# A change to a kernel

A Trainium2 kernel in raw Bass. Each change is traced through the code before it is run; then its result is given, and at the end why.

## The inputs

From the reference program:

~~~python
kernel_name = 'mk_flamingo_gated_d1_seqx_r4_a84ed0'
~~~

The reference program's inputs, by name, type and shape:

~~~text
x: float32 [1, 2048, 256]
ctx_768: float32 [1, 1601, 192]
g_xattn: float32 [1]
g_ffn: float32 [1]
L0_xattn_Wq: float32 [256, 256]
L0_xattn_bq: float32 [256]
L0_xattn_Wk: float32 [192, 256]
L0_xattn_bk: float32 [256]
L0_xattn_Wv: float32 [192, 256]
L0_xattn_bv: float32 [256]
L0_xattn_W1: float32 [256, 512]
L0_xattn_b1: float32 [512]
L0_xattn_W2: float32 [512, 256]
L0_xattn_b2: float32 [256]
L0_ffn_Wg: float32 [256, 16]
L0_ffn_bg: float32 [16]
L0_ffn_w1: float32 [16, 256, 256]
L0_ffn_b1: float32 [16, 1]
L0_ffn_w2: float32 [16, 256, 256]
L0_ffn_b2: float32 [16, 1]
L0_ffn_w3: float32 [16, 256, 256]
L0_ffn_b3: float32 [16, 1]
~~~

## The kernel

This version passes the check below. Parts that the changes do not touch are left out, as marked.

~~~python
# ... lines 1 to 7 stand in the diff
FF = 2 * D
EX, TOP = 16, 64
EPS = 1e-5
SCALE = 1.0 / DH ** 0.5
QB = 512
NB = T // QB
HG = 4
NG = H // HG
STEPS = NB * NG
QT = QB // 128
KT = -(-S // 128)
# ... lines 19 to 34 stand in the diff
PROJ = ([("k", 0, c, n) for c, n in CHUNKS] + [("k", 1, *CHUNKS[0]), ("q", 0, 0, QB)]
        + [("k", 1, c, n) for c, n in CHUNKS[1:]] + [("q", 1, 0, QB)] + [("q", m, b * QB, QB) for b in range(1, NB) for m in (0, 1)])
NPROJ = len(PROJ)
ON_GPSIMD = [4] + list(range(6, NPROJ))
ON_VECTOR = [c for c in range(NPROJ) if c not in ON_GPSIMD]
SPLIT_BUFS = 6
# ... lines 41 to 43 left out
NEG_AT = 10
TILE_CHUNKS = [HG + 1] * (KT - 1) + [HG]
FIRST_CHUNK = [sum(TILE_CHUNKS[:kt]) for kt in range(KT + 1)]
# ... lines 47 to 76 left out
def ring_bank(j, per_step):
    return 1 if j == per_step - 1 else j % RING
def ring_wait(j, per_step):
    bank = ring_bank(j, per_step)
    before = [k for k in range(j) if ring_bank(k, per_step) == bank]
# ... lines 82 to 84 left out
class Step:
    def __init__(self, n0, r=None):
        self.n0, self.r, self.g = n0, r, n0 % NG
    def after(self, k):
        return Step(self.n0 + k, self.r)
    def count(self, per_step, plus=0):
        const = per_step * self.n0 + plus
        return const if self.r is None else self.r * (per_step * NG) + const
    def use(self, unit):
        k = ORDER[(unit, self.n0 if unit == "neg" else self.n0 // NG)]
        return k if self.r is None else self.r * USES_PER_BLOCK + k
    def block(self, plus=0, scale=1):
        const = (self.n0 // NG + plus) * scale
        return const if self.r is None else self.r * scale + const
    def halves(self, scale):
        const = self.n0 // 2 * scale
        return const if self.r is None else self.r * (NG // 2 * scale) + const
def wait(eng, sem, value):
    if not isinstance(value, int) or value > 0:
        eng.wait_ge(sem, value)
def run_steps(eng, step):
    for n in (0, 1):
        step(Step(n))
    with eng.Fori(0, NB - 1) as r:
        for n in range(2, 2 + NG):
# ... lines 110 to 121 stand in the diff
    with es:
        def sb(name, shape, dt):
            return es.enter_context(nc.sbuf_tensor(name, shape, dt))
        def pb(name, shape, dt):
            return es.enter_context(nc.psum_tensor(name, shape, dt))
        def sem(name):
# ... lines 128 to 140 stand in the diff
        probs = p_flat.rearrange("p (s h n) -> p s h n", s=2, h=HG)
        w_exp = region[:, :].rearrange("p (l e k o) -> p l e k o", l=3, e=EX, k=2)
        x_in = sb("x_in", [128, T // 128, D], F32)
        xn_t = sb("xn_t", [128, 2 * T], F32)
        xn_tv = xn_t[:, :].rearrange("p (k n) -> p k n", k=2)
# ... lines 146 to 152 stand in the diff
        wv_sb = sb("wv_sb", [CH + 1, 2, D], F32)
        bqk = sb("bqk", [128, 2, 2], F32)
        w1_sb = sb("w1_sb", [128, 2, FF], F32)
        b1_sb = sb("b1_sb", [128, 4], F32)
        w2_sb = sb("w2_sb", [128, 4, D], F32)
        b2_sb = sb("b2_sb", [128, D], F32)
# ... lines 159 to 171 left out
        x2 = sb("x2", [128, QT, D], F32)
        xn2 = sb("xn2", [128, QT, D], F32)
        att_raw = sb("att_raw", [128, 2, QB], F32)
        den = sb("den", [128, H * QB // 128], F32)
        den_inv = sb("den_inv", [128, H * QB // 128], F32)
        rden = sb("rden", [128, QB], F32)
# ... lines 178 to 196 stand in the diff
        cand_id_scr = dram("cand_id_scr", [EX * NC * TOP, 1], U32)
        id_table = dram("id_table", [LAST0 + QB, 1], U32)
        row_table = dram("row_table", [LAST0 + QB, D], F32)
        odd_sum = dram("odd_sum", [T, D], F32)
        ps_s = pb("ps_s", [128, RING, 512], F32)
        ps_a = pb("ps_a", [128, RING, 512], F32)
        ps_v = pb("ps_v", [128, 512], F32)
        ps_m = pb("ps_m", [128, 512], F32)
# ... lines 205 to 225 stand in the diff
        den_moved, den_inverted = [sem(f"den_moved{i}") for i in range(2)], sem("den_inverted")
        logit_stored = sem("logit_stored")
        x2_free, xn2_free = sem("x2_free"), sem("xn2_free")
        chunk_logits = cand_space[0:EX * NC, 0:TC]
        cand = cand_space[0:EX * NC, TC:TC + TOP]
# ... lines 231 to 252 left out
        w_in = [sem(f"w_in{l}") for l in range(3)]
        chunk_in, cand_ready, cand_stored, cand_id_stored, cand_e_in = (
            sem("chunk_in"), sem("cand_ready"), sem("cand_stored"), sem("cand_id_stored"), sem("cand_e_in"))
        early_step, early_stored, top_step = sem("early_step"), sem("early_stored"), sem("top_step")
        place_ready, slots_filled, place_in = sem("place_ready"), sem("slots_filled"), sem("place_in")
        sum_ready, weight_ready, weight_in = sem("sum_ready"), sem("weight_ready"), sem("weight_in")
        negtop_ready, top_exp, last_logits = sem("negtop_ready"), sem("top_exp"), sem("last_logits")
        token_in = [sem(f"token_in{a}") for a in range(EX // 2)]
        token_f_ready, odd_filled, odd_ready = sem("token_f_ready"), sem("odd_filled"), sem("odd_ready")
        zeros_ready, odd_zero = sem("zeros_ready"), sem("odd_zero")
        x_gathered = [sem(f"x_gathered{a}") for a in range(EX // 2)]
        t_filled, t_free, l_filled = sem("t_filled"), sem("t_free"), sem("l_filled")
        relu_done, y_ready = sem("relu_done"), sem("y_ready")
        scattered = [sem(f"scattered{h}") for h in range(2)]
        merged = sem("merged")
# ... lines 268 to 270 left out
        slots = ps_a[:, 2, 0:EX]
        ps_t = [ps_a[:, 0, :], ps_a[:, 1, :], ps_v[:, :]]
        ps_l = [ps_s[:, i, :] for i in range(3)]
# ... lines 274 to 281 stand in the diff
            if s.n0 < STEPS - 1:
                return ps_s[:, ring_bank(j, TILES), :]
            return (ps_s if j % (2 * RING) < RING else ps_a)[:, j % RING, :]
# ... lines 285 to 287 left out
        def _(sp):
            for k in range(2):
                sp.dma_start(ctx_sb[0:CH, k, :], ctx_t[k * CH:(k + 1) * CH, :]).then_inc(ctx_in, 16)
                if k == 0:
                    sp.dma_start(wk_sb[:, :, :], wk.rearrange("(k p) o -> p k o", k=2)).then_inc(ctx_in, 16)
# ... lines 293 to 297 left out
            sp.dma_start(ident[:, :], const["ident"]).then_inc(ident_in, 16)
            sp.dma_start(gate_in[:, :], gates).then_inc(gates_in, 16)
            sp.dma_start(bqk[:, :, :], b_qk).then_inc(ctx_in, 16)
            sp.dma_start(wq_sb[:, :, :], wq.rearrange("(k p) o -> p k o", k=2)).then_inc(q_in, 16)
            for b in range(1, NB):
                load_x(b)
# ... lines 304 to 313 stand in the diff
                sp.dma_start(id_table[LAST0:LAST0 + QB, :], const["last_tokens"]).then_inc(mlp_in, 16)
                sp.dma_start(b2_sb[:, :], b2).then_inc(mlp_in, 16)
# ... lines 316 to 318 left out
                sp.dma_start(wg_sb[:, :, :], wg.rearrange("(k p) o -> p k o", k=2)).then_inc(mlp_in, 16)
                sp.dma_start(bg_sb[:, :], bg).then_inc(mlp_in, 16)
# ... lines 321 to 352 stand in the diff
                    wait(sp, spare_free, Step(s.n0 - NG, s.r).use("bc1") + 1)
                sp.dma_start(den[s.g * 128 // NG:(s.g + 1) * 128 // NG, :],
                             pv_raw[DH:128:32, s.g % 2, :]).then_inc(den_moved[s.g % 2], 16)
                for h in range(HG):
                    r0 = (s.g % 2) * HG * DH + h * DH
                    sp.dma_start(att_raw[r0:r0 + DH, s.g // 2, :],
                                 pv_raw[32 * h:32 * h + DH, s.g % 2, :]).then_inc(att_moved[s.g % 2], 16)
            def move_inverses(b):
                sp.wait_ge(rden_zero, 1)
                wait(sp, den_inverted, b.block(1))
                sp.dma_start(rden[0:H, :], den_inv[:, :]).then_inc(rden_ready, 16)
            def store_x2(b):
                wait(sp, spare_free, b.use("w2_1") + 1)
                sp.dma_start(out[bass.ds(b.block(scale=QB), QB), :].rearrange("(t p) d -> p t d", p=128),
                             x2[:, :, :]).then_inc(x2_free, 16)
            def store_xn2(b):
                wait(sp, ln_out, b.block(1, QT) + NB * QT)
# ... lines 370 to 372 left out
            def store_logits(b):
                wait(sp, spare_free, b.use("lg") + 1)
                sp.dma_start(logit_scr[:, bass.ds(b.block(scale=QB), QB)],
                             logits[:, bass.ds(b.block(scale=QB), QB)]).then_inc(logit_stored, 16)
            for c in range(4):
# ... lines 378 to 385 stand in the diff
            load_q(Step(1))
            load_mlp()
            sp.wait_ge(zeros_ready, 1)
            sp.dma_start(odd_sum.rearrange("(p t) d -> p t d", p=128),
                         zeros[:, :].rearrange("p (o d) -> p o d", o=1).broadcast_to([128, T // 128, D])
# ... lines 391 to 407 left out
            def step(s):
                if s.n0 >= 1:
                    move_attention(s.after(-1))
                if s.n0 == STEPS - 2:
                    sp.wait_ge(logit_stored, 16 * (NB - 1))
                    sp.dma_start(chunk_logits, logit_scr.rearrange("e (c n) -> (e c) n", c=NC)
                                 ).then_inc(chunk_in, 16)
# ... lines 415 to 421 stand in the diff
                if s.n0 + 2 < STEPS:
                    wait(sp, scores_ready, s.count(TILES, -TILES))
                    load_q(s.after(2))
                if s.n0 >= NG and s.g == 0:
# ... lines 426 to 448 left out
                         ).then_inc(early_stored, 16)
            store_xn2(last)
# ... lines 451 to 464 stand in the diff
                if t == 0:
                    pool.wait_ge(ln_out, T // 128)
                pool.tensor_tensor(out=x_in[:, t, :], in0=x_in[:, t, :], in1=b2_sb[:, :],
                                   op=ALU.add).then_inc(x_biased, 1)
            def gather(pairs, into, sems, table, index, rows, count):
                for a in pairs:
                    if index is token_slot:
                        pool.wait_ge(token_in[a], count)
                    pool.indirect_dma_start(into(a), None, table, bass.IndirectOffsetOnAxis(index[:, a:a + 1], 0),
                                            bounds_check=rows - 1).then_inc(sems[a], 16)
# ... lines 475 to 491 left out
            for g, pairs in enumerate(GROUPS):
                pool.wait_ge(odd_ready, g + 1)
                for a in pairs:
                    pool.wait_ge(y_ready, a + 1)
                    for h, (into, token) in enumerate(((out, token_slot), (odd_sum, token_odd))):
                        if a:
                            pool.wait_ge(scattered[h], 16 * a)
                        pool.indirect_dma_start(into, bass.IndirectOffsetOnAxis(token[0:TOP, a:a + 1], 0),
                                                y_out[h * TOP:(h + 1) * TOP, a, :], None, compute_op=ALU.add,
                                                bounds_check=T - 1).then_inc(scattered[h], 16)
            for h in range(2):
                pool.wait_ge(scattered[h], 16 * PAIRS)
            pool.dma_start(out.rearrange("(p t) d -> p (t d)", p=256), odd_sum.rearrange("(p t) d -> p (t d)", p=256),
                           accum_op=ALU.add, max_dma_last_dim=8 * D * 4).then_inc(merged, 16)
            pool.wait_ge(merged, 16)
        @block.scalar
        def _(act):
            act.wait_ge(eps_ready, 1)
# ... lines 510 to 513 left out
            def transposed_x(b):
                for k in range(2):
                    act.wait_ge(xt_filled, 2 * b + k + 1)
                    act.activation(xn_tv[:, k, b * QB:(b + 1) * QB], (ps_m if k == 0 else ps_v)[:, :],
                                   ACT.Copy).then_inc(xt_free, 1)
            def projected(c):
                kind, m, c0, n = PROJ[c]
                full = SPLIT[c % SPLIT_BUFS][0]
# ... lines 522 to 536 stand in the diff
                act.wait_ge(proj_filled, fill + 1)
                if v == 0:
                    act.wait_ge(v_ones, NG)
                for g in range(NG):
                    cols = slice(g * HG * DH, (g + 1) * HG * DH)
                    last = act.activation(v_cols[g][0:keys, v, :, 0:DH],
                                          ps_s[0:keys, fill % RING, cols].rearrange("p (h d) -> p h d", h=HG),
                                          ACT.Copy)
                last.then_inc(proj_free, 1)
# ... lines 546 to 560 stand in the diff
                    values(i)
# ... lines 562 to 574 stand in the diff
                ps_m = bank(s, name)
                if name.startswith("w1_"):
                    m = int(name[3])
                    wait(act, spare_filled, b.use(name) + 1)
                    act.activation(hidden[:, m, :], ps_m[:, :], ACT.Relu,
                                   bias=b1_sb[:, m:m + 1]).then_inc(spare_free, 1)
                elif name.startswith("tr"):
                    wait(act, spare_filled, b.use(name) + 1)
                    act.activation(xn2_t[:, int(name[2]), :], ps_m[:, :], ACT.Copy).then_inc(spare_free, 1)
                elif name == "lg":
                    wait(act, spare_filled, b.use(name) + 1)
# ... lines 586 to 588 left out
                    act.activation(logits[:, bass.ds(b.block(scale=QB), QB)], ps_m[0:EX, :], ACT.Identity,
                                   bias=bg_sb[:, :]).then_inc(spare_free, 1)
            def router_std(b):
                wait(act, ln_mean, b.block(1, QT) + NB * QT)
                act.activation(std[:, 0:QT], moments[:, 0:QT, 1], ACT.Sqrt, bias=eps[:, :]).then_inc(ln_std, 1)
            def pv_copy(s):
                wait(act, pv_done, s.count(KT, KT))
# ... lines 596 to 599 left out
            def step(s):
# ... lines 601 to 603 left out
                for kt in range(KT):
                    keys = 128 if kt < KT - 1 else KLAST
                    for h in range(HG):
# ... lines 607 to 610 left out
                        act.activation(probs[0:keys, (s.g * KT + kt) % 2, h, :], score_bank(s, j)[0:keys, :], ACT.Exp,
                                       scale=SCALE).then_inc(exp_done, 1)
# ... lines 613 to 638 left out
        def _(dve):
            dve.memset(zeros[:, :], 0.0).then_inc(zeros_ready, 1)
            dve.memset(eps[:, :], EPS).then_inc(eps_ready, 1)
            def moments_of(src, base, t0=0):
                for t in range(QT):
                    dve.bn_stats(stats[:, t0 + t, :], src[:, t, :]).then_inc(ln_stat, 1)
# ... lines 645 to 651 left out
            def normalise(src, blocks_before, t0=0, tiles=range(QT)):
# ... lines 653 to 655 left out
                    wait(dve, ln_rstd, blocks_before + 1)
                for t in tiles:
# ... lines 658 to 672 stand in the diff
                moments_of(x_in[:, b * QT:(b + 1) * QT, :], QT * b, QT * b)
            def x_normal(b):
# ... lines 675 to 680 left out
            dve.memset(rden[:, :], 0.0).then_inc(rden_zero, 1)
            for g in range(NG):
                dve.memset(v_cols[g][:, :, :, DH:DH + 1], 1.0).then_inc(v_ones, 1)
# ... lines 684 to 686 left out
            for c in ON_VECTOR[1:5]:
                split(c)
# ... lines 689 to 699 stand in the diff
                wait(dve, a_free, s.count(ACH, ACH))
                if s.n0 >= 2:
                    wait(dve, spare_filled, Step(s.n0 - 2, s.r).use("neg") + 1)
                dve.tensor_reduce(out=negmax[:, s.g % 2, :],
                                  in_=cmax[:, s.g % 2, :].rearrange("p (u c) -> p u c", c=4),
                                  axis=AX.X, op=ALU.max, negate=True).then_inc(neg_ready, 1)
            def neg_to_parts(s, j):
                if j == 0:
# ... lines 708 to 725 stand in the diff
                if name.startswith("bc"):
                    k = int(name[2])
                    if k == 0:
                        for parity in range(2):
                            wait(dve, att_moved[parity], b.block(1, NG // 2 * ATT_DMAS))
                    wait(dve, spare_filled, b.use(name) + 1)
                    dve.tensor_tensor(out=att_t[:, k, :], in0=ps_m[:, :], in1=att_raw[:, k, :],
                                      op=ALU.mult).then_inc(spare_free, 1)
                elif name.startswith("w2_"):
                    half = int(name[3])
                    if half == 0:
                        wait(dve, x2_free, b.block(scale=16) + 1)
                        dve.wait_ge(x_biased, T // 128)
                    wait(dve, spare_filled, b.use(name) + 1)
                    tiles = slice(2 * half, 2 * half + 2)
                    dve.scalar_tensor_tensor(out=x2[:, tiles, :], in0=ps_m.rearrange("p (t d) -> p t d", t=2),
                                             scalar=gate[:, 0:1],
                                             in1=x_in[:, bass.ds(b.block(scale=QT) + 2 * half, 2), :],
                                             op0=ALU.mult, op1=ALU.add).then_inc(spare_free, 1)
# ... lines 745 to 775 left out
            def step(s):
                chunks = row_max_chunks(s.n0)
                neg_from = FIRST_CHUNK[NEG_AT] + HG
                for kt in range(KT):
                    first, after = (min(c, len(chunks)) for c in FIRST_CHUNK[kt:kt + 2])
                    for i in range(first, after):
                        if i == first + HG:
# ... lines 783 to 796 stand in the diff
                    x_normal(i)
# ... lines 798 to 807 stand in the diff
            dve.tensor_scalar(b2_sb[:, :], b2_sb[:, :], gate[:, 0:1], None, ALU.mult).then_inc(b2_scaled, 1)
            run_steps(dve, step)
            def top_rounds(values, places, src, done):
                for k in range(TOP // 8):
# ... lines 812 to 814 left out
                    dve.max(top8, src).then_inc(done, 1)
# ... lines 816 to 818 left out
                    dve.max_index(places[:, 8 * k:8 * k + 8], top8, src).then_inc(done, 1)
                    dve.wait_ge(done, 3 * k + 2)
                    dve.match_replace(src, top8, src, -3e38).then_inc(done, 1)
# ... lines 822 to 887 left out
        def _(pe):
# ... lines 889 to 891 left out
            def project(c, k):
                kind, m, c0, n = PROJ[c]
# ... lines 894 to 896 left out
                w, src = (wk_sb, ctx_sb) if kind == "k" else (wq_sb, xn_tv)
                rows = CH if kind == "k" else 128
# ... lines 899 to 913 left out
            def values(v, k):
                keys = 128 if v < KT - 1 else KLAST
# ... lines 916 to 919 left out
                rows = CH + k
                last = pe.matmul(ps_s[0:keys, fill % RING, 0:D], ctx_sb[0:rows, k, v * 128:v * 128 + keys],
                                 wv_sb[0:rows, k, :], start=k == 0, stop=k == 1)
# ... lines 923 to 938 stand in the diff
                    wait(pe, spare_free, s.use("neg"))
                else:
                    pe.wait_ge(xt_free, 2 * NB)
                pe.transpose(ps_m[0:HG * QT, 0:128], negmax[:, s.g % 2, :], ident[:, :]).then_inc(spare_filled, 1)
            def unit(s, name):
                b = Step(s.n0 - NG, s.r)
                ps_m = bank(s, name)
                if name == "neg":
                    return transpose_neg(s.after(1))
                wait(pe, spare_free, b.use(name if s.n0 < STEPS else first_of(name)))
                if name.startswith("bc"):
                    if name == "bc0":
                        wait(pe, rden_ready, b.block(1, 16))
# ... lines 952 to 957 left out
                elif name.startswith("w2_"):
                    for t in range(2):
                        rows = slice((2 * int(name[3]) + t) * 128, (2 * int(name[3]) + t + 1) * 128)
# ... lines 961 to 973 left out
            def times_v(s, kt):
                keys = 128 if kt < KT - 1 else KLAST
                wait(pe, exp_done, s.count(TILES, HG * (kt + 1)))
                if kt == 0 and s.n0:
                    wait(pe, pv_out, s.count(1))
# ... lines 979 to 982 left out
            def step(s):
                chunks = row_max_chunks(s.n0)
                todo = iter(chunks)
                def next_chunks(count):
                    for _, (ahead, t, h, c) in zip(range(count), todo):
                        row_max(s.after(ahead), t, h, c)
                for kt in range(KT):
                    keys = 128 if kt < KT - 1 else KLAST
                    for h in range(HG):
                        j = HG * kt + h
                        if s.n0 == STEPS - 1 and RING <= j < 2 * RING:
                            wait(pe, a_free, s.count(ACH, ACH))
                        elif s.n0 * TILES + j >= RING:
                            read = j - 2 * RING + 1 if s.n0 == STEPS - 1 and j >= RING else ring_wait(j, TILES)
# ... lines 997 to 1005 stand in the diff
                        times_v(s.after(-1), KT - 1)
                    for at, name in plan(s.n0):
                        if at == kt:
                            unit(s, name)
                    next_chunks(TILE_CHUNKS[kt] - HG)
# ... lines 1011 to 1013 left out
            pe.wait_ge(ident_in, 16)
            for what, i, *k in PROLOGUE:
                if what == "proj":
                    project(i, *k)
                elif what == "xt":
                    transpose_x(i, *k)
                elif what == "v":
                    values(i, *k)
# ... lines 1022 to 1031 stand in the diff
            times_v(last, KT - 1)
            def to_slots(src, col):
                pairs = ident[0:EX, 0:EX].rearrange("p (a h) -> p h a", h=2)
                for h in range(2):
                    last = pe.matmul(slots[h * TOP:(h + 1) * TOP, col:col + EX // 2], src[:, :], pairs[:, h, :],
# ... lines 1037 to 1047 left out
            pe.wait_ge(spare_free, len(ORDER))
# ... lines 1049 to 1055 left out
            def transpose_rows(i):
                a, l = ITEMS[i]
                if l == 0:
                    pe.wait_ge(x_gathered[a], 32)
                    src = tok_x[:, a, :]
                else:
                    pe.wait_ge(relu_done, RELUS.index((a, l - 1)) + 1)
                    src = h_out[:, a, :]
# ... lines 1064 to 1072 left out
            for i, (a, l) in enumerate(ITEMS):
# ... lines 1074 to 1079 left out
                if l:
                    pe.wait_ge(relu_done, RELUS.index((a, l - 1)) + 1)
                elif a >= 3:
                    pe.wait_ge(y_ready, OUTS.index((a - 3, 2)) + 1)
# ... lines 1084 to 1093 left out
def prologue_order():
    def halves(what, i):
        return [(what, i, 0), (what, i, 1)]
    order = sum((halves("proj", c) for c in range(4)), []) + halves("xt", 0) + halves("proj", 4) + halves("proj", 5)
    order += sum((halves("v", v) for v in range(KT)), [])
    rest = sum((halves("proj", c) for c in range(6, 10)), [])
# ... lines 1100 to 1106 stand in the diff
        while rest and spent < (i + 1) / (SPREAD * len(chunks)) * total:
            order.append(rest.pop(0))
            spent += cost[order[-1][0]]
    return order + rest
def prologue_order_dve():
    order = [u for u in PROLOGUE if u[0] == "max" or u[0] == "xt" and u[1] and not u[2]]
    for b in range(1, NB):
        at = order.index(("xt", b, 0))
        order.insert(max(0, at - 8), order.pop(at))
    return order
PROLOGUE = prologue_order()
PROLOGUE_DVE = prologue_order_dve()
FILLS = [u[:2] for u in PROLOGUE if u[0] in ("proj", "v") and not u[2]]
# ... lines 1120 to 1147 stand in the diff
        "b1": rows(L0_xattn_b1, 4),
        "w2": np.asarray(L0_xattn_W2),
        "b2": np.broadcast_to(np.asarray(L0_xattn_b2), (128, D)),
        "wg": np.asarray(L0_ffn_Wg),
        "bg": np.asarray(L0_ffn_bg).reshape(EX, 1),
# ... lines 1153 to 1169 left out
~~~

## The check

Each version is built for the chip and then run in the instruction-level simulator with its race detector on. The run must end, and the outputs must be finite and agree with the reference within bounds. A version can fail by a data race, a semaphore race, a deadlock, NaN or inf, wrong values, a read of memory that it has not written, or a refusal by the build. The simulator fills memory that was never written with NaN and refuses most reads of bytes that still belong to an earlier tile.

## Change 1, to the kernel above

~~~diff
--- before.py
+++ after.py
@@ -1,7 +1,7 @@
 import concourse.bass as bass
 from concourse import mybir
 from contextlib import ExitStack
-F32, BF16, U32, I32 = mybir.dt.float32, mybir.dt.bfloat16, mybir.dt.uint32, mybir.dt.int32
+F32, F32R, U32 = mybir.dt.float32, mybir.dt.float32r, mybir.dt.uint32
 ALU, ACT, AX = mybir.AluOpType, mybir.ActivationFunctionType, mybir.AxisListType
 T, D, C, S = 2048, 256, 192, 1601
 H, DH = 16, 16
@@ -19,16 +19,19 @@
 KLAST = S - (KT - 1) * 128
 TILES = HG * KT
 RING = 3
-KC = -(-S // 4)
-CHUNKS = [(c * KC, min(KC, S - c * KC)) for c in range(4)]
+SP = S + 1
+CHUNKS = [(0, 402), (402, 400), (802, 400), (1202, 400)]
 QCHUNKS = HG * 4
 ACH = QT * QCHUNKS
 LEAD = 1
-PARTS = 3 * DH * 2
+PARTS = 3 * DH
 LATE_LOADS = 10
 HM = 8
+PM = HM // 2
+PG = HG // 2
+HALF = 64
 CH = C // 2
-K_WORDS, Q_WORDS, V_WORDS = HG * S // 2, HG * QB // 2, KT * HG * (DH + 1)
+K_WORDS, Q_WORDS, V_WORDS = PG * SP, PG * QB, KT * HG * (DH + 1)
 GROUP_WORDS = K_WORDS + Q_WORDS + V_WORDS
 EXPERT_WORDS = 2 * D
 FIT = [0, 0, 2 * GROUP_WORDS // EXPERT_WORDS, 3 * GROUP_WORDS // EXPERT_WORDS, 3 * EX]
@@ -110,12 +113,18 @@
             step(Step(n, r))
     for n in (STEPS - 2, STEPS - 1):
         step(Step(n))
+HEAD_CHUNKS = [(2 * p + side, c) for p in range(PG) for c in range(4) for side in range(2)]
+LAST_CHUNK = HEAD_CHUNKS[-1]
+def nth_chunk(t, h, c):
+    return t * QCHUNKS + HEAD_CHUNKS.index((h, c))
+def rows_of(h, count):
+    return slice(h % 2 * HALF, h % 2 * HALF + count)
 def row_max_chunks(n0):
     out = []
     for q in range(QT):
         ahead, t = 1 + (q + LEAD) // QT, (q + LEAD) % QT
         if n0 + ahead < STEPS:
-            out += [(ahead, t, h, c) for h in range(HG) for c in range(4)]
+            out += [(ahead, t, h, c) for h, c in HEAD_CHUNKS]
     return out
 def flamingo(nc, const, x, ctx_t, wq, b_qk, wk, wv, bv, w1, b1, w2, b2, wg, bg, gates, ew, eb, out):
     es = ExitStack()
@@ -128,13 +137,14 @@
             return es.enter_context(nc.semaphore(name))
         def dram(name, shape, dt):
             return nc.dram_tensor(name, shape, dt, kind="Internal").ap()
+        region_at = -(-nc.sbuf_base // 32) * 32
         region = sb("region", [128, 3 * EX * 2 * D], F32)
         k_rows, q_rows, v_cols = [], [], []
         for g in range(NG):
             at = g * GROUP_WORDS
-            k_rows.append(region[:, at:at + K_WORDS].bitcast(BF16).rearrange("p (h s) -> p h s", h=HG))
+            k_rows.append(nc.alloc_sbuf_tensor_at(f"k_rows{g}", [128, PG, SP], F32, offset=region_at + 4 * at))
             at += K_WORDS
-            q_rows.append(region[:, at:at + Q_WORDS].bitcast(BF16).rearrange("p (h n) -> p h n", h=HG))
+            q_rows.append(nc.alloc_sbuf_tensor_at(f"q_rows{g}", [128, PG, QB], F32, offset=region_at + 4 * at))
             at += Q_WORDS
             v_cols.append(region[:, at:at + V_WORDS].rearrange("p (k h d) -> p k h d", k=KT, h=HG))
         p_flat = region[:, NG * GROUP_WORDS:NG * GROUP_WORDS + 2 * HG * QB]
@@ -146,7 +156,7 @@
         hidden = xn_t[:, 0:4 * QB].rearrange("p (m n) -> p m n", m=4)
         att_t = xn_t[:, 4 * QB:6 * QB].rearrange("p (k n) -> p k n", k=2)
         xn2_t = xn_t[:, 6 * QB:8 * QB].rearrange("p (k n) -> p k n", k=2)
-        ctx_sb = sb("ctx_sb", [128, 2, S], F32)
+        ctx_sb = sb("ctx_sb", [128, 2, SP], F32)
         logits = ctx_sb[0:EX, :, :].rearrange("p k s -> p (k s)")[:, 0:T]
         wq_sb = sb("wq_sb", [128, 2, D], F32)
         wk_sb = sb("wk_sb", [CH, 2, D], F32)
@@ -178,19 +188,16 @@
         pv_raw = sb("pv_raw", [128, 2, QB], F32)
         cmax = sb("cmax", [128, 2, HG * QT * 4], F32)
         negmax = sb("negmax", [128, 2, HG * QT], F32)
-        neg_parts = sb("neg_parts", [HG * QT, 3, 128], BF16)
-        neg_rest = sb("neg_rest", [HG * QT, 128], F32)
+        neg_parts = sb("neg_parts", [HG * QT, 2, 128], F32)
         cand_space = sb("cand_space", [128, 1024], F32)
-        split_own = sb("split_own", [128, 2, 7 * QB // 2], F32)
-        def three_parts(buf):
-            return buf.bitcast(BF16).rearrange("p (j n) -> p j n", j=3)
-        SPLIT = [(buf[:, 0:QB], buf[:, QB:2 * QB], three_parts(buf[:, 2 * QB:7 * QB // 2]))
+        split_own = sb("split_own", [128, 2, 3 * QB], F32)
+        x2_flat, pv_flat = (b[:, :, :].rearrange("p a n -> p (a n)") for b in (x2, pv_raw))
+        SPLIT = [(buf[:, 0:QB], buf[:, QB:2 * QB], buf[:, 2 * QB:3 * QB])
                  for buf in (p_flat[:, 0:4 * QB], p_flat[:, 4 * QB:8 * QB], split_own[:, 0, :], split_own[:, 1, :])]
-        x2_flat, pv_flat = (b[:, :, :].rearrange("p a n -> p (a n)") for b in (x2, pv_raw))
-        SPLIT += [(att_raw[:, 0, :], att_raw[:, 1, :], three_parts(pv_flat[:, 0:3 * QB // 2])),
-                  (x2_flat[:, 0:QB], x2_flat[:, QB:2 * QB], three_parts(cand_space[:, 0:3 * QB // 2]))]
-        q_scr = [dram(f"q_scr{m}", [3, 128, T], BF16) for m in range(2)]
-        k_scr = [dram(f"k_scr{m}", [3, 128, S], BF16) for m in range(2)]
+        SPLIT += [(att_raw[:, 0, :], att_raw[:, 1, :], pv_flat[:, 0:QB]),
+                  (x2_flat[:, 0:QB], x2_flat[:, QB:2 * QB], cand_space[:, 0:QB])]
+        q_scr = [dram(f"q_scr{m}", [HM, 2, DH, T], F32) for m in range(2)]
+        k_scr = [dram(f"k_scr{m}", [HM, 2, DH, SP], F32) for m in range(2)]
         xn2_scr = dram("xn2_scr", [T - QB, D], F32)
         logit_scr = dram("logit_scr", [EX, T - QB], F32)
         cand_scr = dram("cand_scr", [EX * NC, TOP], F32)
@@ -205,21 +212,20 @@
         ctx_in, q_in, v_in, mlp_in = sem("ctx_in"), sem("q_in"), sem("v_in"), sem("mlp_in")
         x_loaded = [sem(f"x_loaded{b}") for b in range(NB)]
         gates_in, gates_ready = sem("gates_in"), sem("gates_ready")
-        eps_ready, ident_in, ones_in, v_ones, rden_zero = (
-            sem("eps_ready"), sem("ident_in"), sem("ones_in"), sem("v_ones"), sem("rden_zero"))
+        eps_ready, ident_in, v_ones, rden_zero = sem("eps_ready"), sem("ident_in"), sem("v_ones"), sem("rden_zero")
         b2_scaled, x_biased = sem("b2_scaled"), sem("x_biased")
         ln_stat, ln_mean, ln_std, ln_rstd, ln_out = (
             sem("ln_stat"), sem("ln_mean"), sem("ln_std"), sem("ln_rstd"), sem("ln_out"))
         xt_filled, xt_free = sem("xt_filled"), sem("xt_free")
         proj_filled, proj_free, part1_ready = sem("proj_filled"), sem("proj_free"), sem("part1_ready")
-        part2_ready = sem("part2_ready")
+        k_ones = sem("k_ones")
         split_v, split_g = sem("split_v"), sem("split_g")
         stored = [sem(f"stored{c}") for c in range(NPROJ)]
         k_relaid = [sem(f"k_relaid{g}") for g in range(NG)]
         q_loaded = [sem(f"q_loaded{g}") for g in range(NG)]
         a_filled, a_free, neg_ready = sem("a_filled"), sem("a_free"), sem("neg_ready")
         spare_filled, spare_free = sem("spare_filled"), sem("spare_free")
-        neg_split, neg_rows = sem("neg_split"), sem("neg_rows")
+        neg_high, neg_rows = sem("neg_high"), sem("neg_rows")
         scores_ready, exp_done, pv_done, pv_out = (
             sem("scores_ready"), sem("exp_done"), sem("pv_done"), sem("pv_out"))
         att_moved, rden_ready = [sem(f"att_moved{i}") for i in range(2)], sem("rden_ready")
@@ -274,8 +280,10 @@
         tail_banks = [ps_m[:, :], ps_a[:, 0, :], ps_a[:, 1, :], ps_a[:, 2, :]]
         block = es.enter_context(nc.Block())
         def part(c, j, n):
-            return SPLIT[c % SPLIT_BUFS][2][:, 2 - j if PROJ[c][0] == "k" else j, 0:n]
-        NEG_DMAS, ATT_DMAS = 3 * 16, HG * 16
+            return SPLIT[c % SPLIT_BUFS][1 + j][:, 0:n]
+        def scores_of(x):
+            return x.bitcast(F32R)
+        NEG_DMAS, ATT_DMAS, ROW_DMAS = 2 * 16, HG * 16, 4 * 16
         def bank(s, name):
             return ps_m[:, :] if s.n0 < STEPS else tail_banks[int(name[-1]) if name != "lg" else 0]
         def score_bank(s, j):
@@ -304,10 +312,6 @@
             sp.dma_start(wv_sb[0:CH, :, :], wv.rearrange("(k p) o -> p k o", k=2)).then_inc(v_in, 16)
             sp.dma_start(wv_sb[CH:CH + 1, 1, :], bv).then_inc(v_in, 16)
             sp.dma_start(ctx_sb[CH:CH + 1, 1, :], const["ones_row"]).then_inc(v_in, 16)
-            def load_ones():
-                for g in range(NG):
-                    sp.dma_start(k_rows[g][PARTS:PARTS + 3, :, :].rearrange("p h s -> p (h s)"), const["ones"]
-                                 ).then_inc(ones_in, 16)
             def load_mlp():
                 sp.dma_start(spread[:, :, :], const["spread"]).then_inc(mlp_in, 16)
                 sp.dma_start(off[:, :], const["offsets"]).then_inc(mlp_in, 16)
@@ -321,32 +325,43 @@
                 sp.dma_start(eb_sb[:, :, :], eb).then_inc(mlp_in, 16)
             def store(c):
                 kind, m, c0, n = PROJ[c]
-                if c in ON_VECTOR:
-                    sp.wait_ge(split_v, 3 * (ON_VECTOR.index(c) + 1))
-                else:
-                    sp.wait_ge(split_g, 2 * (ON_GPSIMD.index(c) + 1))
-                sp.dma_start((k_scr if kind == "k" else q_scr)[m][:, :, c0:c0 + n].rearrange("j p n -> p j n"),
-                             SPLIT[c % SPLIT_BUFS][2][:, :, 0:n]).then_inc(stored[c], 16)
+                scr = (k_scr if kind == "k" else q_scr)[m]
+                sp.wait_ge(part1_ready, c + 1)
+                for j in range(2):
+                    if j and c in ON_VECTOR:
+                        sp.wait_ge(split_v, ON_VECTOR.index(c) + 1)
+                    elif j:
+                        sp.wait_ge(split_g, ON_GPSIMD.index(c) + 1)
+                    sp.dma_start(scr[:, j, :, c0:c0 + n], part(c, j, n)).then_inc(stored[c], 16)
             def relay_k(g):
-                m, h0 = g * HG // HM, g * HG % HM
+                m, p0 = g // 2, g % 2 * PG
                 for c in range(NPROJ):
                     if PROJ[c][:2] == ("k", m):
-                        sp.wait_ge(stored[c], 16)
-                for row, parts in ((0, 3), (3, 2), (5, 1)):
-                    src = k_scr[m][3 - parts:3, :, :].rearrange("j (d h) n -> (j d) h n", h=HM)
-                    sp.dma_start(k_rows[g][row * DH:(row + parts) * DH, :, :],
-                                 src[:, h0:h0 + HG, :]).then_inc(k_relaid[g], 16)
+                        sp.wait_ge(stored[c], 32)
+                sp.wait_ge(k_ones, 2 * (g + 1))
+                for side in range(2):
+                    src = k_scr[m][side * PM + p0:side * PM + p0 + PG, :, :, :]
+                    row = side * HALF
+                    sp.dma_start(k_rows[g][row:row + DH, :, :],
+                                 src[:, 0, :, :].rearrange("a d n -> d a n")).then_inc(k_relaid[g], 16)
+                    sp.dma_start(k_rows[g][row + DH:row + 3 * DH, :, :],
+                                 src.rearrange("a j d n -> (j d) a n")).then_inc(k_relaid[g], 16)
             def load_q(s):
-                m, h0 = s.g * HG // HM, s.g * HG % HM
-                for row, parts in ((0, 3), (3, 2), (5, 1)):
-                    src = q_scr[m][0:parts, :, :].rearrange("j (d h) n -> (j d) h n", h=HM)
-                    sp.dma_start(q_rows[s.g][row * DH:(row + parts) * DH, :, :],
-                                 src[:, h0:h0 + HG, bass.ds(s.block(scale=QB), QB)]).then_inc(q_loaded[s.g], 16)
+                m, p0 = s.g // 2, s.g % 2 * PG
+                for side in range(2):
+                    src = q_scr[m][side * PM + p0:side * PM + p0 + PG, :, :, bass.ds(s.block(scale=QB), QB)]
+                    row = side * HALF
+                    sp.dma_start(q_rows[s.g][row:row + 2 * DH, :, :],
+                                 src.rearrange("a j d n -> (j d) a n")).then_inc(q_loaded[s.g], 16)
+                    sp.dma_start(q_rows[s.g][row + 2 * DH:row + 3 * DH, :, :],
+                                 src[:, 0, :, :].rearrange("a d n -> d a n")).then_inc(q_loaded[s.g], 16)
             def put_neg(s):
-                for j in range(3):
-                    sp.wait_ge(neg_split, s.count(3, j + 1))
-                    sp.dma_start(q_rows[s.g][PARTS + j:PARTS + j + 1, :, :].rearrange("p h n -> p (h n)"),
-                                 neg_parts[:, j, :]).then_inc(neg_rows, 16)
+                wait(sp, spare_free, s.use("neg") + 1)
+                for side in range(2):
+                    row = side * HALF + PARTS
+                    sp.dma_start(q_rows[s.g][row:row + 2, :, :].rearrange("j a (t n) -> j (a t) n", t=QT),
+                                 neg_parts[side * PG * QT:(side + 1) * PG * QT, :, :].rearrange_multi_partition("p j n -> j p n")
+                                 ).then_inc(neg_rows, 16)
             def move_attention(s):
                 wait(sp, pv_out, s.count(1, 1))
                 if s.g == 0 and s.n0 >= NG:
@@ -378,8 +393,7 @@
                 store(c)
             relay_k(0)
             store(5)
-            load_ones()
-            sp.wait_ge(stored[5], 16)
+            sp.wait_ge(stored[5], 32)
             load_q(Step(0))
             store(4)
             relay_k(1)
@@ -415,7 +429,7 @@
                     load_experts(0, 2)
                 if s.n0 == 1:
                     for c in range(9, NPROJ):
-                        sp.wait_ge(stored[c], 16)
+                        sp.wait_ge(stored[c], 32)
                 prev = Step(s.n0 - NG, s.r)
                 if s.n0 > NG and s.g == 1:
                     store_x2(prev)
@@ -451,14 +465,13 @@
             store_x2(last)
         @block.gpsimd
         def _(pool):
-            for i, c in enumerate(ON_GPSIMD):
+            for g in range(NG):
+                for side in range(2):
+                    pool.memset(k_rows[g][side * HALF + 32:(side + 1) * HALF, :, :], 1.0).then_inc(k_ones, 1)
+            for c in ON_GPSIMD:
                 n = PROJ[c][3]
-                full, rest, _ = SPLIT[c % SPLIT_BUFS]
                 pool.wait_ge(part1_ready, c + 1)
-                pool.tensor_tensor(out=rest[:, 0:n], in0=full[:, 0:n], in1=part(c, 0, n),
-                                   op=ALU.subtract).then_inc(split_g, 1)
-                pool.wait_ge(part2_ready, i + 1)
-                pool.tensor_tensor(out=part(c, 2, n), in0=rest[:, 0:n], in1=part(c, 1, n),
+                pool.tensor_tensor(out=part(c, 1, n), in0=SPLIT[c % SPLIT_BUFS][0][:, 0:n], in1=part(c, 0, n),
                                    op=ALU.subtract).then_inc(split_g, 1)
             pool.wait_ge(b2_scaled, 1)
             for t in range(T // 128):
@@ -522,15 +535,11 @@
                 fill = FILLS.index(("proj", c))
                 act.wait_ge(proj_filled, fill + 1)
                 if c >= SPLIT_BUFS:
-                    act.wait_ge(stored[c - SPLIT_BUFS], 16)
+                    act.wait_ge(stored[c - SPLIT_BUFS], 32)
                 act.activation(full[:, 0:n], ps_s[:, fill % RING, 0:n], ACT.Identity,
                                bias=bqk[:, 0 if kind == "q" else 1, m:m + 1]).then_inc(proj_free, 1)
                 act.wait_ge(proj_free, fill + 1)
-                act.activation(part(c, 0, n), full[:, 0:n], ACT.Copy).then_inc(part1_ready, 1)
-            def second_part(c):
-                n = PROJ[c][3]
-                act.wait_ge(split_g, 2 * ON_GPSIMD.index(c) + 1)
-                act.activation(part(c, 1, n), SPLIT[c % SPLIT_BUFS][1][:, 0:n], ACT.Copy).then_inc(part2_ready, 1)
+                act.activation(scores_of(part(c, 0, n)), full[:, 0:n], ACT.Copy).then_inc(part1_ready, 1)
             def values(v):
                 keys = 128 if v < KT - 1 else KLAST
                 fill = FILLS.index(("v", v))
@@ -546,15 +555,11 @@
             act.wait_ge(gates_in, 16)
             act.activation(gate[:, :], gate_in[:, :], ACT.Tanh).then_inc(gates_ready, 1)
             act.wait_ge(ctx_in, 64)
-            waiting = []
             for what, i in [u[:2] for u in PROLOGUE if u[0] != "max" and u[2]]:
-                ready, waiting = waiting, []
                 if what == "proj":
                     projected(i)
                     if i == 0:
                         block_std(0)
-                    if i in ON_GPSIMD:
-                        waiting = [i]
                 elif what == "xt":
                     transposed_x(i)
                 else:
@@ -562,13 +567,9 @@
                     if i == KT - 4:
                         for b in range(1, NB):
                             block_std(b)
-                for c in ready:
-                    second_part(c)
-            for c in waiting:
-                second_part(c)
             for c in range(NPROJ - SPLIT_BUFS, NPROJ):
                 if c % SPLIT_BUFS not in (2, 3):
-                    act.wait_ge(stored[c], 16)
+                    act.wait_ge(stored[c], 32)
             act.wait_ge(mlp_in, 16 * LATE_LOADS)
             def unit(s, name):
                 b = Step(s.n0 - NG, s.r)
@@ -658,15 +659,9 @@
                     dve.tensor_scalar(xn2[:, t, :], src[:, t, :], moments[:, t0 + t, 0:1], rstd[:, t0 + t:t0 + t + 1],
                                       ALU.subtract, ALU.mult).then_inc(ln_out, 1)
             def split(c):
-                n, i = PROJ[c][3], ON_VECTOR.index(c)
-                full, rest, _ = SPLIT[c % SPLIT_BUFS]
+                n = PROJ[c][3]
                 dve.wait_ge(part1_ready, c + 1)
-                dve.tensor_tensor(out=rest[:, 0:n], in0=full[:, 0:n], in1=part(c, 0, n),
-                                  op=ALU.subtract).then_inc(split_v, 1)
-                dve.wait_ge(split_v, 3 * i + 1)
-                dve.tensor_copy(part(c, 1, n), rest[:, 0:n]).then_inc(split_v, 1)
-                dve.wait_ge(split_v, 3 * i + 2)
-                dve.tensor_tensor(out=part(c, 2, n), in0=rest[:, 0:n], in1=part(c, 1, n),
+                dve.tensor_tensor(out=part(c, 1, n), in0=SPLIT[c % SPLIT_BUFS][0][:, 0:n], in1=part(c, 0, n),
                                   op=ALU.subtract).then_inc(split_v, 1)
             def x_moments(b):
                 dve.wait_ge(x_loaded[b], 16)
@@ -689,11 +684,11 @@
             for b in range(1, NB):
                 x_moments(b)
             def row_max(s, t, h, c):
-                g_local = (t * HG + h) * 4 + c
+                g_local = nth_chunk(t, h, c)
                 if g_local == 0 and s.n0 >= 2:
                     wait(dve, neg_ready, s.count(1, -1))
                 wait(dve, a_filled, s.count(ACH, g_local + 1))
-                col = (h * QT + t) * 4 + c
+                col = ((h % 2 * PG + h // 2) * QT + t) * 4 + c
                 dve.reduce_max(cmax[:, s.g % 2, col:col + 1], ps_a[:, ring_bank(g_local, ACH), 0:CHUNKS[c][1]],
                                AX.X).then_inc(a_free, 1)
             def neg_max(s):
@@ -708,18 +703,11 @@
                     wait(dve, spare_filled, s.use("neg") + 1)
                     if s.n0 >= 1:
                         wait(dve, neg_rows, s.count(NEG_DMAS))
-                    dve.tensor_copy(neg_parts[:, 0, :], ps_m[0:HG * QT, 0:128]).then_inc(neg_split, 1)
+                    dve.tensor_copy(scores_of(neg_parts[:, 0, :]), ps_m[0:HG * QT, 0:128]).then_inc(neg_high, 1)
                 if j == 1:
-                    wait(dve, neg_split, s.count(3, 1))
-                    dve.tensor_tensor(out=neg_rest[:, :], in0=ps_m[0:HG * QT, 0:128], in1=neg_parts[:, 0, :],
+                    wait(dve, neg_high, s.count(1, 1))
+                    dve.tensor_tensor(out=neg_parts[:, 1, :], in0=ps_m[0:HG * QT, 0:128], in1=neg_parts[:, 0, :],
                                       op=ALU.subtract).then_inc(spare_free, 1)
-                if j == 2:
-                    wait(dve, spare_free, s.use("neg") + 1)
-                    dve.tensor_copy(neg_parts[:, 1, :], neg_rest[:, :]).then_inc(neg_split, 1)
-                if j == 3:
-                    wait(dve, neg_split, s.count(3, 2))
-                    dve.tensor_tensor(out=neg_parts[:, 2, :], in0=neg_rest[:, :], in1=neg_parts[:, 1, :],
-                                      op=ALU.subtract).then_inc(neg_split, 1)
             def unit(s, name):
                 b = Step(s.n0 - NG, s.r)
                 ps_m = bank(s, name)
@@ -783,14 +771,14 @@
                             between(s, kt)
                         ahead, t, h, c = chunks[i]
                         row_max(s.after(ahead), t, h, c)
-                        if (t, h, c) == (QT - 1, HG - 1, 3):
+                        if (t, h, c) == (QT - 1, *LAST_CHUNK):
                             neg_max(s.after(ahead))
-                        if neg_from <= i < neg_from + 4:
+                        if neg_from <= i < neg_from + 2:
                             neg_to_parts(s.after(1), i - neg_from)
                     if after - first <= HG:
                         between(s, kt)
                     if kt == NEG_AT and s.n0 == STEPS - 2:
-                        for j in range(4):
+                        for j in range(2):
                             neg_to_parts(s.after(1), j)
             for what, i, *_ in PROLOGUE_DVE:
                 if what == "xt":
@@ -798,10 +786,10 @@
                 else:
                     q, h, c = i
                     row_max(Step(q // QT), q % QT, h, c)
-                    if i == (QT - 1, HG - 1, 3):
+                    if i == (QT - 1, *LAST_CHUNK):
                         neg_max(Step(0))
-                    if i == (QT, 1, 0):
-                        for j in range(4):
+                    if i == (QT, *HEAD_CHUNKS[4]):
+                        for j in range(2):
                             neg_to_parts(Step(0), j)
             dve.wait_ge(mlp_in, 16 * LATE_LOADS)
             dve.wait_ge(gates_ready, 1)
@@ -923,16 +911,19 @@
                 if k:
                     last.then_inc(proj_filled, 1)
             def row_max(s, t, h, c):
-                g_local = (t * HG + h) * 4 + c
+                g_local = nth_chunk(t, h, c)
                 if g_local == 0:
-                    wait(pe, q_loaded[s.g], s.block(1, 3 * 16))
+                    wait(pe, q_loaded[s.g], s.block(1, ROW_DMAS))
                     if s.n0 < NG:
-                        pe.wait_ge(k_relaid[s.n0], 3 * 16)
+                        pe.wait_ge(k_relaid[s.n0], ROW_DMAS)
                 if s.n0 or g_local >= RING:
                     wait(pe, a_free, s.count(ACH, ring_wait(g_local, ACH)))
                 c0, n = CHUNKS[c]
-                pe.matmul(ps_a[:, ring_bank(g_local, ACH), 0:n], q_rows[s.g][0:PARTS, h, t * 128:(t + 1) * 128],
-                          k_rows[s.g][0:PARTS, h, c0:c0 + n], start=True, stop=True).then_inc(a_filled, 1)
+                rows = rows_of(h, PARTS)
+                pe.matmul(ps_a[:, ring_bank(g_local, ACH), 0:n],
+                          scores_of(q_rows[s.g][rows, h // 2, t * 128:(t + 1) * 128]),
+                          scores_of(k_rows[s.g][rows, h // 2, c0:c0 + n]),
+                          start=True, stop=True).then_inc(a_filled, 1)
             def transpose_neg(s):
                 wait(pe, neg_ready, s.count(1, 1))
                 if s.n0:
@@ -997,9 +988,12 @@
                             wait(pe, exp_done, s.count(TILES, read))
                         if kt == 0 and h == 0:
                             wait(pe, neg_rows, s.count(NEG_DMAS, NEG_DMAS))
-                        pe.matmul(score_bank(s, j)[0:keys, :], k_rows[s.g][0:PARTS + 3, h, kt * 128:kt * 128 + keys],
-                                  q_rows[s.g][0:PARTS + 3, h, :], start=True, stop=True).then_inc(scores_ready, 1)
-                        next_chunks(1)
+                        rows = rows_of(h, PARTS + 2)
+                        pe.matmul(score_bank(s, j)[0:keys, :],
+                                  scores_of(k_rows[s.g][rows, h // 2, kt * 128:kt * 128 + keys]),
+                                  scores_of(q_rows[s.g][rows, h // 2, :]), start=True, stop=True).then_inc(scores_ready, 1)
+                        if h % 2:
+                            next_chunks(2)
                     if kt:
                         times_v(s, kt - 1)
                     elif s.n0:
@@ -1022,10 +1016,9 @@
                 else:
                     q, h, c = i
                     row_max(Step(q // QT), q % QT, h, c)
-                    if i == (QT, 0, 2):
+                    if i == (QT, *HEAD_CHUNKS[2]):
                         transpose_neg(Step(0))
             pe.wait_ge(proj_free, NPROJ + KT)
-            pe.wait_ge(ones_in, 16 * NG)
             pe.wait_ge(mlp_in, 16 * LATE_LOADS)
             run_steps(pe, step)
             last, past = Step(STEPS - 1), Step(STEPS)
@@ -1100,7 +1093,7 @@
     for b in range(1, NB):
         rest += halves("xt", b) + halves("proj", 8 + 2 * b) + halves("proj", 9 + 2 * b)
     cost = {"proj": 2.0, "xt": 1.5}
-    chunks = [("max", (q, h, c)) for q in range(QT + LEAD) for h in range(HG) for c in range(4)]
+    chunks = [("max", (q, h, c)) for q in range(QT + LEAD) for h, c in HEAD_CHUNKS]
     total, spent = sum(cost[u[0]] for u in rest), 0.0
     for i, chunk in enumerate(chunks):
         order.append(chunk)
@@ -1120,28 +1113,26 @@
 def kernel(x, ctx_768, g_xattn, g_ffn, L0_xattn_Wq, L0_xattn_bq, L0_xattn_Wk, L0_xattn_bk, L0_xattn_Wv,
            L0_xattn_bv, L0_xattn_W1, L0_xattn_b1, L0_xattn_W2, L0_xattn_b2, L0_ffn_Wg, L0_ffn_bg, L0_ffn_w1,
            L0_ffn_b1, L0_ffn_w2, L0_ffn_b2, L0_ffn_w3, L0_ffn_b3):
-    import ml_dtypes
     import numpy as np
     import concourse.bacc as bacc
     from concourse.bass_utils import run_bass_kernel_spmd
-    def d_major(a):
+    def side_major(a):
         a = np.asarray(a)
-        return a.reshape(-1, 2, HM, DH).transpose(0, 1, 3, 2).reshape(-1, D)
+        return a.reshape(-1, 2, PM, 2, DH).transpose(0, 1, 3, 2, 4).reshape(-1, D)
     def rows(a, k):
         return np.asarray(a).reshape(k, 128).T
     head_of_row = np.arange(D).reshape(2, 128) // DH
     arrays = {
         "ident": np.eye(128, dtype=np.float32),
         "spread": (np.arange(128)[:, None, None] == head_of_row).astype(np.float32),
-        "ones": np.ones((3, HG * S), ml_dtypes.bfloat16),
-        "ones_row": np.ones((1, S), np.float32),
+        "ones_row": np.ones((1, SP), np.float32),
         "offsets": np.array(offsets(), np.float32).T,
         "last_tokens": np.arange(T - QB, T, dtype=np.uint32).reshape(QB, 1),
         "x": np.asarray(x)[0],
-        "ctx_t": np.asarray(ctx_768)[0].T,
-        "wq": d_major(L0_xattn_Wq),
-        "bqk": np.stack([rows(d_major(L0_xattn_bq), 2), rows(d_major(L0_xattn_bk), 2)], axis=1),
-        "wk": d_major(L0_xattn_Wk),
+        "ctx_t": np.asarray(ctx_768)[0].T[:, [*range(S), S - 1]],
+        "wq": side_major(L0_xattn_Wq),
+        "bqk": np.stack([rows(side_major(L0_xattn_bq), 2), rows(side_major(L0_xattn_bk), 2)], axis=1),
+        "wk": side_major(L0_xattn_Wk),
         "wv": np.asarray(L0_xattn_Wv),
         "bv": np.asarray(L0_xattn_bv).reshape(1, D),
         "w1": np.asarray(L0_xattn_W1),
~~~

### Trace

1. Hunks in order.
- Header: BF16 and I32 go, F32R comes. SP = 1602, CHUNKS (0,402),(402,400),(802,400),(1202,400), PARTS = 48, new PM, PG, HALF, new K_WORDS and Q_WORDS.
- HEAD_CHUNKS, LAST_CHUNK, nth_chunk, rows_of; row_max_chunks uses the new order.
- k_rows and q_rows become F32 tensors placed over region; ctx_sb is widened.
- neg_parts is F32 with two parts; neg_rest goes; SPLIT holds full/high/low; scratch is [HM, 2, DH, n].
- Semaphores: ones_in, part2_ready and neg_split go; k_ones and neg_high come.
- SP: load_ones goes; store, relay_k, load_q and put_neg are rewritten; stored waits become 32.
- Pool: ones memsets and one subtract per projection.
- ACT: high part written as F32R; second_part goes.
- DVE: split, row_max column and neg_to_parts with j = 0, 1.
- PE: F32R matmuls on row halves, next_chunks(2) on odd h.
- Host: side_major, extra ctx column.

2. Region layout. K_WORDS = 2·1602 = 3204, Q_WORDS = 1024, V_WORDS = 13·4·17 = 884, so a group is 5112 words. Four groups are 20448, plus p_flat 4096 gives 24544, within 24576. FIT: 10224//512 = 19 and 15336//512 = 29, as with the old 5110-word group. `region_at` rounds the base before `sb("region", ...)` to 32, which matches if the allocator rounds likewise; the code prints no allocator alignment. Elsewhere split_own shrinks by 2048 bytes and neg_rest vanishes, so space falls.

3. Do the chunks cover the keys? 402+400+400+400 = 1602; column 1601 duplicates key 1600 through `[*range(S), S - 1]`, so a maximum is unaffected. Scores read 128·12 + 65 = 1601 columns. The longest chunk fits a 512-word bank. logits needs 2048 of 3204 words. All sizes fit.

4. Head mapping. side_major reorders (m, pair, side, d) to (m, side, pair, d), so projection partition = side·64 + pair·16 + d. `scr[:, j, :, c0:c0 + n]` walks (a, d), a = side·4 + pair: 128 rows in the same order. The shapes [8,16,n] and [128,n] differ, but `rden[0:H, :]` from `den_inv` (16×512 from 128×64) is an existing copy with unequal shapes. For g = 3: m = 1, p0 = 2, local h = 3 gives side 1, pair 3, head 8+7 = 15 = 4·3+3. Correct. Values keep natural head order in v_cols, as h indexes them directly.

5. Product terms. k rows: 0–15 high, 16–31 high, 32–47 low. q rows: 0–15 high, 16–31 low, 32–47 high. Products are hh, h·l, l·h. In `(j d) a n` the j stride is 16 row lengths and the d stride one, so they merge. Dropping low·low leaves an error of second order. The row_max pass uses the same 48 rows, and a slightly inexact maximum cancels in the softmax. No value fault appears.

6. The ones. Pool writes rows 32–63 and 96–127 of each k_rows; increments 2 per group. relay_k(g) waits `k_ones` ≥ 2(g+1) before its DMA overwrites rows 32–47, so WAW is ordered. Scores read rows 0–49 or 64–113: 48 and 49 are ones. PE reaches them through `k_relaid[s.n0]` ≥ 64, four DMAs at 16, issued behind k_ones. Start partitions 32 and 96 lie on quadrant edges. This replaces the dropped `ones_in` wait.

7. Negative maxima. DVE puts column (side·2 + pair)·4 + t, ending at chunk; the reduced negmax column is side·8 + pair·4 + t, becoming the partition after the transpose. put_neg takes partitions side·8..+8 and writes q rows 48/49 (112/113), `(a t)` by n: a stride 512, t stride 128, so they merge. Order matches. Rows 50–63 of q are never read.

8. Is the source form `rearrange_multi_partition("p j n -> j p n")` legal? It puts the partition step in dim 1 of an SBUF-side pattern. The Trainium skill's DMA rules say such a pattern mis-addresses on silicon, with the partition taken from dim 0, and that neuron-cc rejects the plain transposed form. The helper's name shows that the builder offers a deliberate route, and its lowering is not printed. Shapes agree at [2, 8, 128]. This stays an open risk for H or F.

9. neg synchronisation. j = 0 waits the transposed bank and neg_rows ≥ 32·n0, hence the previous two DMAs have finished reading neg_parts. j = 1 waits `neg_high` ≥ n0+1, reads the bank and increments spare_free. put_neg waits spare_free ≥ use+1, which implies both parts. PE waits neg_rows ≥ 32(n0+1); the next put_neg cannot be issued before the earlier count is full, so no mixing.

10. Positions. neg_max fires at (3, LAST_CHUNK) = (3, 3, 3), chunk 47 of a step; neg_from = 50+4 = 54, so j runs at 54 and 55. At STEPS−2 there are 48 chunks and the fallback loop runs both j. In the prologue HEAD_CHUNKS[2] and [4] keep indices 2 and 4 of the old order, so PE still transposes before DVE waits.

11. PE chunk pace: 2 after h = 1, 2 after h = 3, then 1 for every kt but the last: five per kt and four in the last, as TILE_CHUNKS says. The first row_max moves behind the second score rather than the first. DVE's matching order is unchanged; scores wait on ACT's exp_done, the first of a step also on `neg_rows`, and three of the last step on `a_free` instead. No cycle forms.

12. Row tiles. Successive matmuls alternate row tiles 0 and 64. The skill's PSUM page warns about two row tiles writing one bank. HEAD_CHUNKS neighbours use banks j % 3 (bank 1 for the last of a step), and each reuse waits `a_free` of the previous reader; scores do the same with exp_done, three of the last step with `a_free`. Closed.

13. Split buffers. ACT rewrites full/high only after stored[c−6] ≥ 32, both DMAs. Their reader of full (DVE for 0, 1, 2, 3, 5; Pool otherwise) finished before the low store. split_v is one per projection: store(5) waits 5, index 4 + 1. For c = 10, high is now in att_raw[:,1]; move_attention(0) writes it before SP's own stored wait, yet ACT waited stored[10] before pv_copy, whose pv_out SP waits on. c = 11 in x2 closes through the same ACT wait and the later unit chain. c = 14, 15 use split_own alone.

14. F32R operands. Widths 402, 400, 512 and 128 are even; the 65-key stationary is odd, but its moving side is 512. High parts are written through `scores_of`; low parts and the Pool ones are written as F32 and reach PE under a bitcast, mostly through DMA. Whether a builder check demands rounded producers is not printed; 1.0 is representable either way. A second H risk.

15. Weighing. Ordering, layout and counts all close. What remains is builder acceptance: the partition-moving put_neg source first, then F32R producers and the overlaid tensors. The riskiest access is put_neg's read of neg_parts, ordered by `wait(sp, spare_free, s.use("neg") + 1)`. The forecast is a pass, with a build refusal as the main alternative.

Verdict before the run: it passes the check (chance of passing: 68 in 100).

### Result

The version was refused by the build.

~~~text
AssertionError: SBUF tensor q_rows0_50 offset=29328 not aligned to 32
  line 1156, in kernel: flamingo(nc, ap, ap["x"], ap["ctx_t"], ap["wq"], ap["bqk"], ap["wk"], ap["wv"], ap["bv"], ap["w1"], ap["b1"],
  line 147, in flamingo: q_rows.append(nc.alloc_sbuf_tensor_at(f"q_rows{g}", [128, PG, QB], F32, offset=region_at + 4 * at))
~~~

## Trying a fix

The message says that `q_rows0_50` was placed at byte 29328, not a multiple of 32. Group 0 puts it 4·3204 = 12816 bytes after `region_at`; 12816 leaves 16 over 32. The change made `q_rows` a placed tensor behind `K_WORDS`. With `q_rows` first, its 4096 bytes and the group's 20448 = 32·639 bytes keep all eight tensors aligned, where padding `K_WORDS` to 3208 alone would misalign group 1. A draft with that swap alone was refused at `put_neg`: `dma_start` takes no `MultiPartitionAP`, the risk of step 8. So `put_neg` also has to keep the source partition in dim 0: one DMA for each side and part, an [8, 128] source into one row of 1024 words, as the earlier version copied it. `NEG_DMAS` has to count four.

~~~diff
--- before.py
+++ after.py
@@ -143,8 +143,8 @@
         for g in range(NG):
             at = g * GROUP_WORDS
+            q_rows.append(nc.alloc_sbuf_tensor_at(f"q_rows{g}", [128, PG, QB], F32, offset=region_at + 4 * at))
+            at += Q_WORDS
             k_rows.append(nc.alloc_sbuf_tensor_at(f"k_rows{g}", [128, PG, SP], F32, offset=region_at + 4 * at))
             at += K_WORDS
-            q_rows.append(nc.alloc_sbuf_tensor_at(f"q_rows{g}", [128, PG, QB], F32, offset=region_at + 4 * at))
-            at += Q_WORDS
             v_cols.append(region[:, at:at + V_WORDS].rearrange("p (k h d) -> p k h d", k=KT, h=HG))
         p_flat = region[:, NG * GROUP_WORDS:NG * GROUP_WORDS + 2 * HG * QB]
@@ -284,5 +284,5 @@
         def scores_of(x):
             return x.bitcast(F32R)
-        NEG_DMAS, ATT_DMAS, ROW_DMAS = 2 * 16, HG * 16, 4 * 16
+        NEG_DMAS, ATT_DMAS, ROW_DMAS = 4 * 16, HG * 16, 4 * 16
         def bank(s, name):
             return ps_m[:, :] if s.n0 < STEPS else tail_banks[int(name[-1]) if name != "lg" else 0]
@@ -359,8 +359,8 @@
                 wait(sp, spare_free, s.use("neg") + 1)
                 for side in range(2):
-                    row = side * HALF + PARTS
-                    sp.dma_start(q_rows[s.g][row:row + 2, :, :].rearrange("j a (t n) -> j (a t) n", t=QT),
-                                 neg_parts[side * PG * QT:(side + 1) * PG * QT, :, :].rearrange_multi_partition("p j n -> j p n")
-                                 ).then_inc(neg_rows, 16)
+                    for j in range(2):
+                        row = side * HALF + PARTS + j
+                        sp.dma_start(q_rows[s.g][row:row + 1, :, :].rearrange("p a n -> p (a n)"),
+                                     neg_parts[side * PG * QT:(side + 1) * PG * QT, j, :]).then_inc(neg_rows, 16)
             def move_attention(s):
                 wait(sp, pv_out, s.count(1, 1))
~~~

Group size, `v_cols`, `p_flat` and `FIT` keep their values. Each side and part moves 8·128 = 1024 words in (pair, t, n) order into its own row. The DVE and PE waits on `neg_rows` both follow `NEG_DMAS`, now 64 a step, and the next `put_neg` follows the DVE wait for the full count. The main remaining risk is the build's view of F32R operands whose low parts and ones are written as F32, not reached so far. Chance of passing: 66 in 100.

The patched version failed with a data race.

~~~text
RaceCondition: Serialization hazard (Pool instruction with Q7 core 0 writing SBUF partitions 32-47 then Pool instruction with Q7 core 2 writing SBUF partitions 32-47): the earlier instruction is Pool instruction #11 and engine Pool is only synchronized with Pool instructions through #4 when the current instruction issues; two Q7 cores both reading, or both writing, the same 16 SBUF partitions at the same time can corrupt data and hang the Pool engine (seen on trn2 hardware). Make the Pool engine wait for the earlier instruction's completion before it issues the current one.
Earlier instruction:
I-455 :  PL Memset out=[dt.float32@k_rows3_56_set+102528:[[3204, 32], [1, 3204]]] mode=Const constant=1065353216  update:S[k_ones]++1
Current instruction:
[cut]
~~~

### A second try, on top of the first

The run shows the build refusals gone; the race detector now names a fault they hid. The earlier instruction is the Pool memset of `k_rows3` at element 102528 = 32·3204, so partition 32, part of the change's new ones loop. Q7 cores are counted from the operand's start partition, so core 0 writes partitions 32-47 there. The current instruction is cut; it is a Pool write by core 2 to the same partitions, as an operand starting at partition 0 gives. That is likely the first subtract of the `ON_GPSIMD` loop. It waits only on `part1_ready`, which says nothing of the memsets, and Pool's program order does not hold its cores together. A repair has to make Pool wait for all 2·NG memsets once, before that loop. Between memsets no wait is needed: starts 32 and 96 give the cores disjoint partitions.

~~~diff
--- before.py
+++ after.py
@@ -469,4 +469,5 @@
                 for side in range(2):
                     pool.memset(k_rows[g][side * HALF + 32:(side + 1) * HALF, :, :], 1.0).then_inc(k_ones, 1)
+            pool.wait_ge(k_ones, 2 * NG)
             for c in ON_GPSIMD:
                 n = PROJ[c][3]
~~~

The eight increments of `k_ones` all come from Pool memsets issued before the wait, so it is reachable and adds no cycle, and no count changes. Every printed Pool subtract and the `x_in` addition start at partition 0, so they share one core mapping. Since the build is accepted, the F32R refusal is no longer a concern. What remains is a later race over the overlaid tensors or in left-out Pool lines, or wrong values. Chance of passing: 77 in 100.

The patched version passed the check.

The last run confirms that waiting for all eight `k_ones` increments ends the Pool hazard; the patched version was not run on a chip. The patch cures the fault: starts at 96 clash with later starts at 0 as well, so none of the eight is spare. It gives up the overlap of the memsets with the first subtract. Earlier edits leave `put_neg` four DMAs instead of two. No printed run tests that rewrite alone.

## Why change 1 failed

The 32-byte rule belongs to a tensor placed with `alloc_sbuf_tensor_at`, and only the message states it. The earlier kernel was protected by slicing `region`: its `q_rows` began after 4 · 1601 // 2 = 3202 words, or 12808 bytes, also no multiple of 32, and it passed. The address is still a multiple of 4, as the Trainium skill's SBUF page requires of an fp32 operand start.

The second fault has a rule of its own. In a Pool compute instruction the Q7 cores are counted from the operand's start partition, and two cores must not both read, or both write, the same 16 partitions at the same time. The Trainium skill's GPSIMD page says that consecutive Pool instructions are no barrier between the cores. Of the Pool compute instructions printed before the change, each starts at partition 0, so each core kept its own partitions. The memsets at 32 and 96 ended that, and `part1_ready` comes from ACT, not from them.

On a chip. The build refuses this version, so no program exists and nothing reaches a chip.

The trace in hindsight. Step 2 went wrong. It counted words per group and asked only whether `region_at` matches the allocator's base. It noted the rounding to 32 but never applied it to `offset=region_at + 4 * at` after `at += K_WORDS`. The printed rounding hints at the granularity, and one division, 12816 / 32 = 400.5, shows the miss.

Step 3's "All sizes fit" checked extents and not starts. Step 15 named "the overlaid tensors" as a risk but gave no arithmetic, and ranked the source of `put_neg` first.

Step 6 followed the memsets to SP and PE but not to Pool's own next instructions. It saw that starts 32 and 96 lie on quadrant edges and did not ask which Q7 core serves them. So step 15's "Ordering, layout and counts all close" was false for the layout and for the ordering.

Step 13 also has a false clause. `move_attention(0)` writes `att_raw[:, 0, :]`, since `s.g // 2` is 0, and not the high part in `att_raw[:, 1, :]`. That half is first written for step 2. The ACT wait on `stored[10]` covers both halves, so the clause decided nothing.

Step 8's suspicion has no printed message of its own. The first try reports a refusal there and rewrites the source, so the passing run says nothing for the old form. Step 14's suspicion is settled: the patched version keeps its F32R operands and F32-written low parts and ones, and passes.

To carry over. When views of one SBUF buffer become tensors placed at computed offsets, reduce each offset in bytes modulo the placement granularity, here 32, for every tensor inside the group and not only for the group base. When a Pool instruction starts at another partition than its neighbours, work out which Q7 core serves each 16 partitions, and wait where two cores could both read, or both write, the same 16 partitions.
